# A change to a kernel

A Trainium2 kernel in raw Bass. Each change is traced through the code before it is run; then its result is given, and at the end why.

## The inputs

From the reference program:

~~~python
kernel_name = 'mk_adj_preln_d1_adj_r2_8ef8c2'
_drawn_inputs = setup_inputs
def setup_inputs(seed: int=0):
    np.random.seed(seed)
    _w = jnp.asarray
    def _rec_inputs():
        import jax
        import jax.numpy as jnp
        _gk = jax.random.key(seed)
        x = 7.22e-05 + 1 * jax.random.normal(jax.random.fold_in(_gk, 1), (32, 256, 128), jnp.float32)
        _a = jax.random.bernoulli(jax.random.fold_in(_gk, 2), 0.0078125, (32, 256, 256))
        _af = _a.astype(jnp.float32)
        adj = _af
        _nm = jnp.ones((32, 256), dtype=bool)
        nodemask = jnp.where(_nm, 1.0, 0.0).astype(jnp.float32)
        return (x, adj, nodemask)
    x, adj, nodemask = _rec_inputs()
    def _L0_gnn_setup():
        import jax, jax.numpy as jnp
        import numpy as np
        B, N, D, C, L = (64, 256, 128, 128, 5)
        EDGE_P = 0.02
        def _gru_cell(m, h, w_ih, w_hh, b_ih, b_hh):
            gi = m @ w_ih.T + b_ih
            gh = h @ w_hh.T + b_hh
            i_r, i_z, i_n = jnp.split(gi, 3, axis=-1)
            h_r, h_z, h_n = jnp.split(gh, 3, axis=-1)
            r = jax.nn.sigmoid(i_r + h_r)
            z = jax.nn.sigmoid(i_z + h_z)
            n = jnp.tanh(i_n + r * h_n)
            return (1.0 - z) * n + z * h
        key = jax.random.key(seed)
        ks = jax.random.split(key, 8)
        x = jax.random.normal(ks[0], (B, N, D), dtype=jnp.float32)
        adj = (jax.random.uniform(ks[1], (B, N, N)) < EDGE_P).astype(jnp.float32)
        mask = jnp.ones((B, N), dtype=jnp.float32)
        s = 1.0 / np.sqrt(C).astype(np.float32)
        weight = jax.random.uniform(ks[2], (L, C, C), minval=-s, maxval=s, dtype=jnp.float32)
        w_ih = jax.random.uniform(ks[3], (3 * C, C), minval=-s, maxval=s, dtype=jnp.float32)
        w_hh = jax.random.uniform(ks[4], (3 * C, C), minval=-s, maxval=s, dtype=jnp.float32)
        b_ih = jax.random.uniform(ks[5], (3 * C,), minval=-s, maxval=s, dtype=jnp.float32)
        b_hh = jax.random.uniform(ks[6], (3 * C,), minval=-s, maxval=s, dtype=jnp.float32)
        return dict(x=x, adj=adj, mask=mask, weight=weight, w_ih=w_ih, w_hh=w_hh, b_ih=b_ih, b_hh=b_hh)
    _L0_gnn_all = _L0_gnn_setup()
    _L0_gnn_in = {k: v for k, v in _L0_gnn_all.items() if k in ('weight', 'w_ih', 'w_hh', 'b_ih', 'b_hh')}
    del _L0_gnn_all
    return {'x': x, 'adj': adj, 'nodemask': nodemask, 'L0_gnn_weight': _L0_gnn_in['weight'], 'L0_gnn_w_ih': _L0_gnn_in['w_ih'], 'L0_gnn_w_hh': _L0_gnn_in['w_hh'], 'L0_gnn_b_ih': _L0_gnn_in['b_ih'], 'L0_gnn_b_hh': _L0_gnn_in['b_hh']}
def setup_inputs(seed=0):
    import zlib
    import numpy as np
    out = dict(_drawn_inputs(seed))
    spreads = {}
    factors = {}
    for name, (base, spread) in spreads.items():
        noise = np.random.default_rng([zlib.crc32(name.encode()), seed]).standard_normal(out[name].shape)
        drawn = base * np.exp(spread * noise) if base else spread * noise
        out[name] = jnp.asarray(drawn.astype(out[name].dtype))
    for name, factor in factors.items():
        out[name] = (out[name] * factor).astype(out[name].dtype)
    return out
~~~

## The kernel

This version passes the check below. Lines that stand in the diff are not repeated here, as marked.

~~~python
from contextlib import ExitStack
import concourse.bass as bass
from concourse import mybir
FP32 = mybir.dt.float32
FP16 = mybir.dt.float16
I32 = mybir.dt.int32
ALU = mybir.AluOpType
ACT = mybir.ActivationFunctionType
AX = mybir.AxisListType
B, N, D, L = 32, 256, 128, 5
G3 = 3 * D
PAIRS = B // 2
COLS = 2 * N
# ... lines 14 to 19 stand in the diff
S_A = 1.0 / 16.0
S_AGG = S_H * S_A
S_V = 2.0 ** 14
def gnn_program(nc, x, adj, nodemask, weight, w_ih, w_hh, b_ih, b_hh, out):
    x_v = x.rearrange("(t b) (k q) d -> t q (b k) d", b=2, q=128)
    adj_v = adj.rearrange("(t b) (k q) j -> t q (b k) j", b=2, q=128)
    out_v = out.rearrange("(t b) (k q) d -> t q (b k) d", b=2, q=128)
    mask_v = nodemask.rearrange("b (k q) -> (b k) q", q=128)
    ctx = ExitStack()
    with ctx:
        def sb(name, shape, dt):
            return ctx.enter_context(nc.sbuf_tensor(name, shape, dt))
        def pb(name, shape, dt=FP32):
            return ctx.enter_context(nc.psum_tensor(name, shape, dt))
        def sem(name):
            return ctx.enter_context(nc.semaphore(name))
# ... lines 36 to 42 stand in the diff
        ident = sb("ident", [128, 128], FP32)
        ident16 = sb("ident16", [128, 128], FP16)
        ones_row = sb("ones_row", [1, 128], FP32)
        minus_half = sb("minus_half", [128, CH], FP32)
        eps = sb("eps", [128, CH], FP32)
        rows = sb("rows", [70, 128], FP32)
        mask_t = sb("mask_t", [128, 2 * B], FP32)
        bias = sb("bias", [128, 6], FP32)
# ... lines 51 to 57 stand in the diff
        stats = [sb(f"stats{i}", [128, CH, 6], FP32) for i in range(2)]
        moments = [sb(f"moments{i}", [128, CH, 2], FP32) for i in range(2)]
        var_eps = [sb(f"var_eps{i}", [128, CH], FP32) for i in range(2)]
        rstd = [sb(f"rstd{i}", [128, CH], FP32) for i in range(2)]
        xn = [sb(f"xn{i}", [128, CH, D], FP32) for i in range(2)]
        agg = [sb(f"agg{i}", [128, 2, COLS], FP16) for i in range(2)]
        ru = [sb(f"ru{i}", [128, COLS], FP32) for i in range(2)]
# ... lines 65 to 77 stand in the diff
        y = [adj_in[i][:, 2:4, :].rearrange("p a c -> p (a c)") for i in range(2)]
        p_r = pb("p_r", [128, COLS])
        p_z = pb("p_z", [128, COLS])
# ... lines 81 to 93 stand in the diff
        s_ident = sem("ident_ready")
        s_ones = sem("ones_ready")
# ... lines 96 to 101 stand in the diff
        s_moments = sem("moments_ready")
        s_var = sem("var_eps_ready")
        s_rstd = sem("rstd_ready")
        s_xn = sem("xn_ready")
# ... lines 106 to 113 stand in the diff
        s_agglo = sem("agg_lo_ready")
        s_pr = sem("p_r_done")
        s_pz = sem("p_z_done")
        s_pin = sem("p_in_done")
        s_r = sem("r_ready")
        s_z = sem("z_ready")
        s_t = sem("t_ready")
        s_u = sem("u_ready")
        s_n = sem("n_ready")
        s_v = sem("v_own")
        s_zh = sem("zh_ready")
# ... lines 125 to 137 stand in the diff
            eng.wait_ge(s, count)
        def slot(s):
            return s % PAIRS if isinstance(s, int) else s & (PAIRS - 1)
# ... lines 141 to 156 stand in the diff
                for k in range(2):
                    step(i * 2 + k, LAST + 4 + k)
            for s in range(STEPS - 2, STEPS + 3):
                step(s, s)
        def first(k):
            return 0 <= k < PAIRS
        def inner(k):
            return 0 <= k < LAST
        def end(k):
            return LAST <= k < STEPS
        def real(k):
# ... lines 168 to 245 stand in the diff
                    wait(pe, s_ym, o)
                    for c in range(CH):
                        t = nc.tensor.transpose(p_x[:, c * 128:(c + 1) * 128],
# ... lines 249 to 279 stand in the diff
                    hi, lo = hT[:, slot(s), 0, :], hT[:, slot(s), 1, :]
                    ahi, alo = agg[k % 2][:, 0, :], agg[k % 2][:, 1, :]
                    def products(bank, gate, table, data, start, stop):
                        c = gate * D
                        nc.tensor.matmul(bank[:, :], table[:, 0, c:c + D], data[0], start=start, stop=False)
# ... lines 285 to 290 stand in the diff
                    products(p_r, 0, WT, (hi, lo), True, False)
                    wait(pe, s_agglo, s + 1)
                    products(p_r, 0, V, (ahi, alo), False, True).then_inc(s_pr, 1)
                    wait(pe, s_z, s)
                    products(p_z, 1, WT, (hi, lo), True, False)
                    products(p_z, 1, V, (ahi, alo), False, True).then_inc(s_pz, 1)
                    wait(pe, s_u, s)
                    products(p_in, 2, V, (ahi, alo), True, True).then_inc(s_pin, 1)
# ... lines 299 to 320 stand in the diff
                    nc.scalar.activation(hT[:, slot(o), 0, :], h[:, slot(o), :], ACT.Copy).then_inc(s_hi, 1)
# ... lines 322 to 333 stand in the diff
                if real(k + 1):
                    a = s + 1
# ... lines 336 to 349 stand in the diff
                    wait(act, s_pz, s + 1)
                    wait(act, s_hnew, s - 1)
                    nc.scalar.activation(z[k % 2][:, :], p_z[:, :], ACT.Sigmoid, bias=bias_z[:, :],
                                         scale=scales[:, 2:3]).then_inc(s_z, 1)
            run(act, step)
        @block.vector
        def _(dve):
            own = [0]
            def chained(ins):
# ... lines 359 to 436 stand in the diff
                if real(k - 1):
                    o, w = s - 1, (k - 1) % 2
                    wait(dve, s_n, o + 1)
                    nc.vector.scalar_tensor_tensor(n[w][:, :], z[w][:, :], 1.0, n[w][:, :],
                                                   ALU.subtract, ALU.mult).then_inc(s_v, 1)
                    wait(dve, s_v, o + 1)
                    wait(dve, s_zh, o + 1)
                    if end(k - 1):
                        wait(dve, s_ty, o - LAST - 1)
                        target = h_end[w]
                    else:
# ... lines 448 to 461 stand in the diff
                    nc.vector.tensor_tensor(agg[w][:, 1, :], p_agg[:, :], agg[w][:, 0, :], ALU.subtract
                                            ).then_inc(s_agglo, 1)
                if real(k):
                    if k == 0:
                        dve.wait_ge(s_bias, 2)
# ... lines 467 to 473 stand in the diff
            nc.gpsimd.memset(minus_half[:, :], -0.5)
            nc.gpsimd.memset(eps[:, :], EPS).then_inc(s_pool_own, 1)
            nc.gpsimd.memset(ident[:, :], 0.0).then_inc(s_pool_own, 1)
            pool.wait_ge(s_pool_own, 2)
            nc.gpsimd.affine_select(out=ident[:, :], in_=ident[:, :], compare_op=ALU.not_equal, fill=1.0, base=0,
                                    pattern=[[-1, 128]], channel_multiplier=1).then_inc(s_ident, 1)
# ... lines 480 to 487 stand in the diff
                    wait(pool, s_var, q + 1)
                    nc.gpsimd.tensor_tensor(rstd[w][:, :], var_eps[w][:, :], minus_half[:, :], ALU.pow
                                            ).then_inc(s_rstd, 1)
                if inner(k - 2):
                    o = s - 2
# ... lines 493 to 500 stand in the diff
                if end(k - 2):
                    o = s - 2 - LAST
                    w = k % 2
                    wait(pool, s_ym, o + 1)
                    nc.gpsimd.tensor_tensor(y[w], y[w], xs[:, slot(o), :, :].rearrange("p c d -> p (c d)"), ALU.add
                                            ).then_inc(s_y, 1)
                if real(k):
                    wait(pool, s_z, s + 1)
                    wait(pool, s_hnew, s - 1)
                    nc.gpsimd.tensor_tensor(zh[k % 2][:, :], z[k % 2][:, :], h[:, slot(s), :], ALU.mult
                                            ).then_inc(s_zh, 1)
            run(pool, step)
_INS = ["x", "adj", "nodemask", "L0_gnn_weight", "L0_gnn_w_ih", "L0_gnn_w_hh", "L0_gnn_b_ih", "L0_gnn_b_hh"]
def kernel(**inputs):
    import numpy as _np
    import concourse.bacc as _bacc
    from concourse import mybir as _mybir
    from concourse.bass_utils import run_bass_kernel_spmd as _run
    nc = _bacc.Bacc("TRN2", target_bir_lowering=False, num_devices=1)
    arrays, args = {}, []
    for name in _INS:
        a = _np.ascontiguousarray(inputs[name])
        arrays[f"in_{name}"] = a
        args.append(nc.dram_tensor(f"in_{name}", a.shape, _mybir.dt.from_np(a.dtype), kind="ExternalInput").ap())
    args.append(nc.dram_tensor("out_0", (B, N, D), FP32, kind="ExternalOutput").ap())
    gnn_program(nc, *args)
    return _run(nc, [arrays], core_ids=[0]).results[0]["out_0"]
~~~

## The check

Each version is built for the chip and then run in the instruction-level simulator with its race detector on. The run must end, and the outputs must be finite and agree with the reference within bounds. A version can fail by a data race, a semaphore race, a deadlock, NaN or inf, wrong values, a read of memory that it has not written, or a refusal by the build. The simulator fills memory that was never written with NaN and refuses most reads of bytes that still belong to an earlier tile.

## Change 1, to the kernel above

~~~diff
--- before.py
+++ after.py
@@ -14,6 +14,10 @@
 LOG_PAIRS = PAIRS.bit_length() - 1
 CH = COLS // 128
 STEPS = L * PAIRS
+PREP = 5
+RAW_PAIR = PREP + 3
+LOOP_END = (PAIRS - PREP) // 2 * 2
+X_GROUPS = [0, 2, PREP, PREP + 4, PAIRS]
 LAST = STEPS - PAIRS
 EPS = 1e-5
 S_H = 256.0
@@ -36,7 +40,7 @@
         xs = sb("xs", [128, PAIRS, CH, D], FP32)
         h = sb("h", [128, PAIRS, COLS], FP32)
         hT = sb("hT", [128, PAIRS, 2, COLS], FP16)
-        hN = sb("hN", [128, PAIRS, CH, 2, D], FP16)
+        hN = sb("hN", [128, PAIRS, 2, CH, D], FP16)
         A = sb("A", [128, PAIRS, CH, N], FP16)
         VT = sb("VT", [128, L, 2, G3], FP16)
         WT = sb("WT", [128, 2, G3], FP16)
@@ -51,7 +55,7 @@
         bias_r = sb("bias_r", [128, 1], FP32)
         bias_z = sb("bias_z", [128, 1], FP32)
         bias_hn = sb("bias_hn", [128, 1], FP32)
-        w_max = sb("w_max", [128, 2], FP32)
+        w_max = sb("w_max", [128, L + 2], FP32)
         top = sb("top", [1, 4], FP32)
         scales = sb("scales", [128, 3], FP32)
         adj_in = [sb(f"adj_in{i}", [128, CH, N], FP32) for i in range(2)]
@@ -65,13 +69,13 @@
         z = [sb(f"z{i}", [128, COLS], FP32) for i in range(2)]
         n = [sb(f"n{i}", [128, COLS], FP32) for i in range(2)]
         zh = [sb(f"zh{i}", [128, COLS], FP32) for i in range(2)]
-        raw = h[:, 8:PAIRS, :].rearrange("p a c -> p (a c)")
+        raw = h[:, RAW_PAIR:PAIRS, :].rearrange("p a c -> p (a c)")
         w_raw = raw[:, 0:640].rearrange("p (l e) -> p l e", l=L)
         ih_raw = raw[:, 640:1024].rearrange("p (g e) -> p g e", g=3)
         hh_raw = raw[:, 1024:1408].rearrange("p (g e) -> p g e", g=3)
         ihT = raw[:, 1408:1792]
         wlT = raw[:, 1792:2432].rearrange("p (l d) -> p l d", l=L)
-        raw2 = hT[:, 8:PAIRS, :, :].rearrange("p a t c -> p (a t c)").bitcast(FP32)
+        raw2 = hT[:, RAW_PAIR:PAIRS, :, :].rearrange("p a t c -> p (a t c)").bitcast(FP32)
         vf = raw2[:, 0:L * G3].rearrange("p (l f) -> p l f", l=L)
         wf = raw2[:, L * G3:(L + 1) * G3]
         h_end = [adj_in[i][:, 0:2, :].rearrange("p a c -> p (a c)") for i in range(2)]
@@ -81,13 +85,13 @@
         p_in = pb("p_in", [128, COLS])
         p_hn = pb("p_hn", [128, COLS])
         p_agg = pb("p_agg", [128, COLS])
-        p_tr = pb("p_tr", [128, CH, 2, D], FP16)
-        p_tp = pb("p_tp", [128, CH, 2, D], FP16)
         p_x = pb("p_x", [128, COLS])
-        v_banks = [p_r, p_z, p_in, p_agg, p_tr[:, :, :, :].rearrange("p c t d -> p (c t d)").bitcast(FP32)]
+        p_s0 = pb("p_s0", [128, COLS])
+        p_s1 = pb("p_s1", [128, COLS])
+        v_banks = [p_r, p_s0, p_agg, p_z, p_in]
         s_small_in = sem("small_in")
         s_w_in = [sem(f"w_in{i}") for i in range(3)]
-        s_x_in = [sem(f"x_in{i}") for i in range(2)]
+        s_x_in = [sem(f"x_in{i}") for i in range(4)]
         s_adj_in = [sem(f"adj_in_sem{i}") for i in range(2)]
         s_out = [sem(f"out_sent{i}") for i in range(2)]
         s_pool_own = sem("pool_own")
@@ -96,6 +100,7 @@
         s_dve_own = sem("dve_own")
         s_pe_setup = sem("pe_setup")
         s_setup_used = sem("setup_used")
+        s_whi = sem("weights_hi")
         s_weights = sem("weights_ready")
         s_bias = sem("bias_ready")
         s_stats_own = sem("stats_own")
@@ -106,8 +111,7 @@
         s_tx = sem("tx_done")
         s_h0hi = sem("h0_hi_ready")
         s_h0lo = sem("h0_lo_ready")
-        s_tp = sem("tp_done")
-        s_hn0 = sem("hn0_ready")
+        s_hn0 = [sem(f"hN0_ready{i}") for i in range(2)]
         s_a = sem("a_ready")
         s_agg = sem("agg_done")
         s_agghi = sem("agg_hi_ready")
@@ -125,13 +129,12 @@
         s_hnew = sem("h_new_ready")
         s_hi = sem("hi_ready")
         s_lo = sem("lo_ready")
-        s_tr = sem("tr_done")
-        s_hn = sem("hN_ready")
+        s_hn = [sem(f"hN_ready{i}") for i in range(2)]
         s_ty = sem("ty_done")
         s_ym = sem("y_masked")
         s_y = sem("y_ready")
         block = ctx.enter_context(nc.Block())
-        OWN_MAX, OWN_TOP, OWN_SCALES = 4, 9, 10
+        OWN_MAX, OWN_TOP = 4, 9
         def wait(eng, s, count):
             if isinstance(count, int) and count <= 0:
                 return
@@ -141,16 +144,16 @@
         def half(s):
             return s >> 1
         def run(eng, step):
-            for s in range(-4, 4):
+            for s in range(-PREP, 4):
                 step(s, s)
-            with eng.Fori(2, 6) as i:
+            with eng.Fori(2, LOOP_END // 2) as i:
                 for k in range(2):
                     step(i * 2 + k, 4 + k)
-            for s in range(12, 16):
+            for s in range(LOOP_END, PAIRS):
                 step(s, s)
-            with eng.Fori(8, LAST // 2) as i:
+            with eng.Fori(PAIRS // 2, LAST // 2) as i:
                 for k in range(2):
-                    step(i * 2 + k, 16 + k)
+                    step(i * 2 + k, PAIRS + k)
             for s in range(LAST, LAST + 4):
                 step(s, s)
             with eng.Fori(LAST // 2 + 2, STEPS // 2 - 1) as i:
@@ -168,78 +171,86 @@
             return 0 <= k < STEPS
         @block.sync
         def _(sp):
+            def load_x(g):
+                pairs = slice(X_GROUPS[g], X_GROUPS[g + 1])
+                sp.dma_start(xs[:, pairs, :, :].rearrange("q t c d -> q (t c) d"),
+                             x_v[pairs].rearrange("t q c d -> q (t c) d")
+                             ).then_inc(s_x_in[g], 16)
             sp.dma_start(ih_raw, w_ih.rearrange("(g f) e -> f g e", g=3)).then_inc(s_w_in[0], 16)
             sp.dma_start(w_raw, weight.rearrange("l d e -> d l e")).then_inc(s_w_in[2], 16)
-            sp.dma_start(hh_raw, w_hh.rearrange("(g f) e -> f g e", g=3)).then_inc(s_w_in[1], 16)
-            def load(q, k):
-                pair = nc.s_assert_within(q, 0, PAIRS - 1, skip_runtime_bounds_check_because="the loop ends there")
-                wait(sp, s_moments, q - 1)
-                sp.dma_start(xs[:, pair, :, :], x_v[pair]).then_inc(s_x_in[k % 2], 16)
-                wait(sp, s_a, q - 1)
-                sp.dma_start(adj_in[k % 2][:, :, :], adj_v[pair]).then_inc(s_adj_in[k % 2], 16)
-            for q in range(2):
-                load(q, q)
-            with sp.Fori(1, PAIRS // 2) as i:
-                for k in range(2):
-                    load(i * 2 + k, k)
-            def store(o, k):
-                pair = nc.s_assert_within(o, 0, PAIRS - 1, skip_runtime_bounds_check_because="the loop ends there")
-                wait(sp, s_y, o + 1)
-                sp.dma_start(out_v[pair], y[k % 2].rearrange("p (c d) -> p c d", c=CH)).then_inc(s_out[k % 2], 16)
-            with sp.Fori(0, PAIRS // 2) as i:
-                for k in range(2):
-                    store(i * 2 + k, k)
-            for k in range(2):
-                sp.wait_ge(s_out[k], 16 * (PAIRS // 2))
+            load_x(0)
+            def slot_of(s):
+                if isinstance(s, int):
+                    return slot(s)
+                return nc.s_assert_within(s - (s >> LOG_PAIRS) * PAIRS, 0, PAIRS - 1,
+                                          skip_runtime_bounds_check_because="it is s modulo PAIRS")
+            def pair_of(q):
+                return nc.s_assert_within(q, 0, PAIRS - 1, skip_runtime_bounds_check_because="the loops end there")
+            def step(s, k):
+                if k == -PREP + 1:
+                    load_x(1)
+                if k in (-2, 0):
+                    load_x(2 + (k == 0))
+                if first(k + PREP - 2):
+                    q, w = s + PREP - 2, (k + PREP - 2) % 2
+                    wait(sp, s_h0lo, q + 1)
+                    sp.dma_start_transpose(hN[:, pair_of(q), :, :, :].rearrange("p t c d -> p (t c) d"),
+                                           hT[:, pair_of(q), :, :].rearrange("p t c -> p (t c)")
+                                           ).then_inc(s_hn0[w], 16)
+                if inner(k - 2):
+                    o = s - 2
+                    wait(sp, s_lo, o + 1)
+                    sp.dma_start_transpose(hN[:, slot_of(o), :, :, :].rearrange("p t c d -> p (t c) d"),
+                                           hT[:, slot_of(o), :, :].rearrange("p t c -> p (t c)")
+                                           ).then_inc(s_hn[k % 2], 16)
+                if first(k + PREP + 1):
+                    q, w = s + PREP + 1, (k + PREP + 1) % 2
+                    wait(sp, s_a, q - 1)
+                    sp.dma_start(adj_in[w][:, :, :], adj_v[pair_of(q)]).then_inc(s_adj_in[w], 16)
+                if end(k - 2):
+                    o = s - 2 - LAST
+                    wait(sp, s_y, o + 1)
+                    sp.dma_start(out_v[pair_of(o)], y[k % 2].rearrange("p (c d) -> p c d", c=CH)
+                                 ).then_inc(s_out[k % 2], 16)
+            sp.dma_start(adj_in[0][:, :, :], adj_v[0]).then_inc(s_adj_in[0], 16)
+            run(sp, step)
+            for w in range(2):
+                sp.wait_ge(s_out[w], 16 * (PAIRS // 2))
         @block.tensor
         def _(pe):
-            pe.wait_ge(s_ident, 2)
-            pe.wait_ge(s_w_in[0], 16)
-            for g in range(3):
-                t = nc.tensor.transpose(p_r[:, g * D:(g + 1) * D], ih_raw[:, g, :], ident[:, :])
-            t.then_inc(s_pe_setup, 1)
-            pe.wait_ge(s_w_in[2], 16)
-            for l in range(L):
-                bank = p_z if l < 4 else p_in
-                c = (l % 4) * D
-                t = nc.tensor.transpose(bank[:, c:c + D], w_raw[:, l, :], ident[:, :])
-            t.then_inc(s_pe_setup, 1)
-            pe.wait_ge(s_w_in[1], 16)
-            for g in range(3):
-                t = nc.tensor.transpose(p_hn[:, g * D:(g + 1) * D], hh_raw[:, g, :], ident[:, :])
-            t.then_inc(s_pe_setup, 1)
-            pe.wait_ge(s_small_in, 48)
-            nc.tensor.transpose(p_x[:, 0:70], rows[:, :], ident[0:70, 0:70]).then_inc(s_pe_setup, 1)
-            pe.wait_ge(s_setup_used, 2)
-            for l in range(L):
-                nc.tensor.matmul(v_banks[l][:, 0:G3], wlT[:, l, :], ihT[:, :], start=True, stop=True
-                                 ).then_inc(s_pe_setup, 1)
-            pe.wait_ge(s_dve_own, OWN_MAX)
-            nc.tensor.transpose(p_hn[0:1, 384:512], w_max[:, 0:1], ident[:, :]).then_inc(s_pe_setup, 1)
-            pe.wait_ge(s_ones, 1)
-            pe.wait_ge(s_dve_own, OWN_TOP)
-            nc.tensor.matmul(p_hn[:, 384:387], ones_row[0:1, :], top[0:1, 0:3], start=True, stop=True
-                             ).then_inc(s_pe_setup, 1)
+            def setup(k):
+                if k == -PREP:
+                    pe.wait_ge(s_ident, 1)
+                    pe.wait_ge(s_w_in[0], 16)
+                    for g in range(3):
+                        t = nc.tensor.transpose(p_s0[:, g * D:(g + 1) * D], ih_raw[:, g, :], ident[:, :])
+                    t.then_inc(s_pe_setup, 1)
+                    pe.wait_ge(s_w_in[2], 16)
+                    for l in range(L):
+                        bank = p_z if l < 4 else p_in
+                        c = (l % 4) * D
+                        t = nc.tensor.transpose(bank[:, c:c + D], w_raw[:, l, :], ident[:, :])
+                    t.then_inc(s_pe_setup, 1)
+                    pe.wait_ge(s_w_in[1], 16)
+                    for g in range(3):
+                        t = nc.tensor.transpose(p_s1[:, g * D:(g + 1) * D], hh_raw[:, g, :], ident[:, :])
+                    t.then_inc(s_pe_setup, 1)
+                    pe.wait_ge(s_small_in, 48)
+                    nc.tensor.transpose(p_hn[:, 0:70], rows[:, :], ident[0:70, 0:70]).then_inc(s_pe_setup, 1)
+                    pe.wait_ge(s_setup_used, 2)
+                    for l in range(L):
+                        nc.tensor.matmul(v_banks[l][:, 0:G3], wlT[:, l, :], ihT[:, :], start=True, stop=True
+                                         ).then_inc(s_pe_setup, 1)
+                if k == -PREP + 2:
+                    pe.wait_ge(s_dve_own, OWN_MAX)
+                    nc.tensor.transpose(p_s1[0:1, 384:512], w_max[:, L + 1:L + 2], ident[:, :]
+                                        ).then_inc(s_pe_setup, 1)
+                    pe.wait_ge(s_ones, 1)
+                    pe.wait_ge(s_dve_own, OWN_TOP)
+                    nc.tensor.matmul(p_s1[:, 384:387], ones_row[0:1, :], top[0:1, 0:3], start=True, stop=True
+                                     ).then_inc(s_pe_setup, 1)
             def step(s, k):
-                if first(k + 3):
-                    q = s + 3
-                    wait(pe, s_xn, q + 1)
-                    wait(pe, s_h0hi, q)
-                    if k + 3 == 0:
-                        pe.wait_ge(s_bias, 1)
-                    for c in range(CH):
-                        t = nc.tensor.transpose(p_x[:, c * 128:(c + 1) * 128], xn[(k + 3) % 2][:, c, :], ident[:, :])
-                    t.then_inc(s_tx, 1)
-                if inner(k - 3):
-                    o = s - 3
-                    wait(pe, s_hi, o + 1)
-                    wait(pe, s_lo, o + 1)
-                    wait(pe, s_hn, o)
-                    for c in range(CH):
-                        for part in range(2):
-                            t = nc.tensor.transpose(p_tr[:, c, part, :], hT[:, slot(o), part, c * 128:(c + 1) * 128],
-                                                    ident16[:, :])
-                    t.then_inc(s_tr, 1)
+                setup(k)
                 if end(k - 2):
                     o = s - 2 - LAST
                     wait(pe, s_hnew, o + LAST + 1)
@@ -249,31 +260,29 @@
                                                 h_end[k % 2][:, c * 128:(c + 1) * 128], ident[:, :])
                     t.then_inc(s_ty, 1)
                 if real(k + 1):
-                    a = s + 1
+                    a, w = s + 1, (k + 1) % 2
                     if first(k + 1):
-                        wait(pe, s_hn0, a + 1)
+                        wait(pe, s_hn0[w], 16 * (half(a) + 1))
                         wait(pe, s_a, a + 1)
                         if k + 1 == 0:
-                            pe.wait_ge(s_weights, 1)
+                            pe.wait_ge(s_setup_used, 7)
                     else:
-                        wait(pe, s_hn, a + 1 - PAIRS)
+                        wait(pe, s_hn[w], 16 * (half(a - PAIRS) + 1))
                     wait(pe, s_agglo, a)
                     for b in range(2):
                         for m in range(4):
-                            half, part = m // 2, m % 2
-                            t = nc.tensor.matmul(p_agg[:, b * N:(b + 1) * N], hN[:, slot(a), 2 * b + half, part, :],
-                                                 A[:, slot(a), 2 * b + half, :], start=(m == 0), stop=(m == 3))
+                            hf, part = m // 2, m % 2
+                            t = nc.tensor.matmul(p_agg[:, b * N:(b + 1) * N], hN[:, slot(a), part, 2 * b + hf, :],
+                                                 A[:, slot(a), 2 * b + hf, :], start=(m == 0), stop=(m == 3))
                     t.then_inc(s_agg, 1)
-                if first(k + 2):
-                    q = s + 2
-                    wait(pe, s_h0hi, q + 1)
-                    wait(pe, s_h0lo, q + 1)
-                    wait(pe, s_hn0, q)
+                if first(k + PREP - 1):
+                    q = s + PREP - 1
+                    wait(pe, s_xn, q + 1)
+                    wait(pe, s_h0hi, q)
                     for c in range(CH):
-                        for part in range(2):
-                            t = nc.tensor.transpose(p_tp[:, c, part, :], hT[:, slot(q), part, c * 128:(c + 1) * 128],
-                                                    ident16[:, :])
-                    t.then_inc(s_tp, 1)
+                        t = nc.tensor.transpose(p_x[:, c * 128:(c + 1) * 128], xn[(k + PREP - 1) % 2][:, c, :],
+                                                ident[:, :])
+                    t.then_inc(s_tx, 1)
                 if real(k):
                     middle = PAIRS <= k < LAST
                     layer = (s >> LOG_PAIRS) if middle else k // PAIRS
@@ -285,6 +294,10 @@
                         nc.tensor.matmul(bank[:, :], table[:, 0, c:c + D], data[1], start=False, stop=False)
                         return nc.tensor.matmul(bank[:, :], table[:, 1, c:c + D], data[0], start=False, stop=stop)
                     V = VT[:, layer, :, :]
+                    if k == 0:
+                        pe.wait_ge(s_weights, 1)
+                    if k == PAIRS:
+                        pe.wait_ge(s_weights, 2)
                     wait(pe, s_t, s)
                     products(p_hn, 2, WT, (hi, lo), True, True)
                     wait(pe, s_r, s)
@@ -299,22 +312,33 @@
             run(pe, step)
         @block.scalar
         def _(act):
-            act.dma_start(rows[0:64, :], mask_v).then_inc(s_small_in, 16)
-            act.dma_start(rows[64:67, :], b_ih.rearrange("(g f) -> g f", g=3)).then_inc(s_small_in, 16)
-            act.dma_start(rows[67:70, :], b_hh.rearrange("(g f) -> g f", g=3)).then_inc(s_small_in, 16)
-            act.wait_ge(s_pe_setup, 1)
-            nc.scalar.activation(ihT[:, :], p_r[:, 0:G3], ACT.Copy).then_inc(s_setup_used, 1)
-            act.wait_ge(s_pe_setup, 2)
-            nc.scalar.activation(wlT[:, 0:4, :].rearrange("p l d -> p (l d)"), p_z[:, :], ACT.Copy)
-            nc.scalar.activation(wlT[:, 4, :], p_in[:, 0:D], ACT.Copy).then_inc(s_setup_used, 1)
-            for l in range(L):
-                act.wait_ge(s_pe_setup, 5 + l)
-                nc.scalar.activation(vf[:, l, :], v_banks[l][:, 0:G3], ACT.Copy).then_inc(s_setup_used, 1)
-            act.wait_ge(s_dve_own, OWN_SCALES)
-            act.wait_ge(s_setup_used, 7)
-            nc.scalar.activation(VT[:, :, 0, :], vf[:, :, :], ACT.Copy, scale=scales[:, 0:1])
-            nc.scalar.activation(WT[:, 0, :], wf[:, :], ACT.Copy, scale=scales[:, 1:2]).then_inc(s_setup_used, 1)
+            def setup(k):
+                if k == -PREP:
+                    act.dma_start(hh_raw, w_hh.rearrange("(g f) e -> f g e", g=3)).then_inc(s_w_in[1], 16)
+                    act.dma_start(rows[0:64, :], mask_v).then_inc(s_small_in, 16)
+                    act.dma_start(rows[64:67, :], b_ih.rearrange("(g f) -> g f", g=3)).then_inc(s_small_in, 16)
+                    act.dma_start(rows[67:70, :], b_hh.rearrange("(g f) -> g f", g=3)).then_inc(s_small_in, 16)
+                    act.wait_ge(s_pe_setup, 1)
+                    nc.scalar.activation(ihT[:, :], p_s0[:, 0:G3], ACT.Copy).then_inc(s_setup_used, 1)
+                    act.wait_ge(s_pe_setup, 2)
+                    nc.scalar.activation(wlT[:, 0:4, :].rearrange("p l d -> p (l d)"), p_z[:, :], ACT.Copy)
+                    nc.scalar.activation(wlT[:, 4, :], p_in[:, 0:D], ACT.Copy).then_inc(s_setup_used, 1)
+                    for l in range(L):
+                        act.wait_ge(s_pe_setup, 5 + l)
+                        nc.scalar.activation(vf[:, l, :], v_banks[l][:, 0:G3], ACT.Copy).then_inc(s_setup_used, 1)
+                if k == -PREP + 3:
+                    act.wait_ge(s_bias, 2)
+                    nc.scalar.activation(WT[:, 0, :], wf[:, :], ACT.Copy, scale=scales[:, 1:2])
+                    act.wait_ge(s_setup_used, 7)
+                    nc.scalar.activation(VT[:, 0, 0, :], vf[:, 0, :], ACT.Copy, scale=scales[:, 0:1]
+                                         ).then_inc(s_whi, 1)
+                if k == 0:
+                    nc.scalar.activation(VT[:, 1:L, 0, :], vf[:, 1:L, :], ACT.Copy, scale=scales[:, 0:1]
+                                         ).then_inc(s_whi, 1)
+                if k + PREP - 1 == RAW_PAIR:
+                    act.wait_ge(s_weights, 2)
             def step(s, k):
+                setup(k)
                 if inner(k - 2):
                     o = s - 2
                     wait(act, s_hnew, o + 1)
@@ -322,12 +346,10 @@
                 if real(k - 1):
                     o = s - 1
                     wait(act, s_u, o + 1)
-                    if k == 1:
-                        act.wait_ge(s_bias, 2)
                     nc.scalar.activation(n[(k - 1) % 2][:, :], ru[(k - 1) % 2][:, :], ACT.Tanh,
                                          bias=bias[:, 2:3], scale=scales[:, 2:3]).then_inc(s_n, 1)
-                if first(k + 3):
-                    q = s + 3
+                if first(k + PREP - 1):
+                    q = s + PREP - 1
                     wait(act, s_tx, q + 1)
                     nc.scalar.activation(h[:, slot(q), :], p_x[:, :], ACT.Relu, scale=S_H)
                     nc.scalar.activation(hT[:, slot(q), 0, :], p_x[:, :], ACT.Relu, scale=S_H).then_inc(s_h0hi, 1)
@@ -336,14 +358,8 @@
                     wait(act, s_agg, a + 1)
                     wait(act, s_pin, a - 1)
                     nc.scalar.activation(agg[(k + 1) % 2][:, 0, :], p_agg[:, :], ACT.Copy).then_inc(s_agghi, 1)
-                if first(k + 2):
-                    q = s + 2
-                    wait(act, s_tp, q + 1)
-                    nc.scalar.activation(hN[:, slot(q), :, :, :], p_tp[:, :, :, :], ACT.Copy).then_inc(s_hn0, 1)
                 if real(k):
                     wait(act, s_pr, s + 1)
-                    if k == 0:
-                        act.wait_ge(s_bias, 2)
                     wait(act, s_n, s - 1)
                     nc.scalar.activation(ru[k % 2][:, :], p_r[:, :], ACT.Sigmoid, bias=bias_r[:, :],
                                          scale=scales[:, 2:3]).then_inc(s_r, 1)
@@ -359,78 +375,91 @@
                 own[0] += 1
                 ins.then_inc(s_dve_own, 1)
                 dve.wait_ge(s_dve_own, own[0])
-            def setup():
-                nc.vector.memset(ones_row[:, :], 1.0).then_inc(s_ones, 1)
-                dve.wait_ge(s_pe_setup, 3)
-                nc.vector.tensor_copy(wf[:, :], p_hn[:, 0:G3]).then_inc(s_dve_own, 1)
-                own[0] += 1
-                dve.wait_ge(s_pe_setup, 4)
-                nc.vector.tensor_scalar(mask_t[:, :], p_x[:, 0:64], 1.0 / S_H, None, ALU.mult)
-                chained(nc.vector.tensor_copy(bias[:, :], p_x[:, 64:70]))
-                nc.vector.tensor_tensor(bias_r[:, :], bias[:, 0:1], bias[:, 3:4], ALU.add)
-                nc.vector.tensor_tensor(bias_z[:, :], bias[:, 1:2], bias[:, 4:5], ALU.add).then_inc(s_bias, 1)
-                dve.wait_ge(s_setup_used, 7)
-                nc.vector.tensor_reduce(w_max[:, 0:1], vf[:, :, :], AX.XY, ALU.max, apply_absolute_value=True)
-                chained(nc.vector.tensor_reduce(w_max[:, 1:2], wf[:, :], AX.X, ALU.max, apply_absolute_value=True))
-                chained(nc.vector.tensor_tensor(w_max[:, 0:1], w_max[:, 0:1], w_max[:, 1:2], ALU.max))
-                assert own[0] == OWN_MAX
-                dve.wait_ge(s_pe_setup, 10)
-                chained(nc.vector.tensor_reduce(top[:, 3:4], p_hn[0:1, 384:512], AX.X, ALU.max))
-                chained(nc.vector.tensor_scalar(top[:, 3:4].bitcast(I32), top[:, 3:4].bitcast(I32), 0x7F800000, None,
-                                                ALU.bitwise_and))
-                chained(nc.vector.tensor_scalar(top[:, 3:4], top[:, 3:4], 2.0 ** -60, 2.0 ** 100, ALU.max, ALU.min))
-                chained(nc.vector.reciprocal(top[:, 0:1], top[:, 3:4]))
-                nc.vector.tensor_scalar(top[:, 2:3], top[:, 3:4], 1.0 / (S_V * S_AGG), None, ALU.mult)
-                nc.vector.tensor_scalar(top[:, 1:2], top[:, 0:1], S_V * S_AGG / S_H, None, ALU.mult)
-                chained(nc.vector.tensor_scalar(top[:, 0:1], top[:, 0:1], S_V, None, ALU.mult))
-                assert own[0] == OWN_TOP
-                dve.wait_ge(s_pe_setup, 11)
-                chained(nc.vector.tensor_copy(scales[:, :], p_hn[:, 384:387]))
-                assert own[0] == OWN_SCALES
-                nc.vector.tensor_scalar(bias_hn[:, :], bias[:, 5:6], scales[:, 0:1], S_AGG, ALU.mult, ALU.mult
-                                        ).then_inc(s_bias, 1)
-                dve.wait_ge(s_setup_used, 8)
-                nc.vector.scalar_tensor_tensor(VT[:, :, 1, :], vf[:, :, :], scales[:, 0:1], VT[:, :, 0, :],
-                                               ALU.mult, ALU.subtract)
-                nc.vector.scalar_tensor_tensor(WT[:, 1, :], wf[:, :], scales[:, 1:2], WT[:, 0, :],
-                                               ALU.mult, ALU.subtract).then_inc(s_weights, 1)
+            def setup(k):
+                if k == -PREP:
+                    nc.vector.memset(ones_row[:, :], 1.0).then_inc(s_ones, 1)
+                if k == -PREP + 1:
+                    dve.wait_ge(s_pe_setup, 3)
+                    nc.vector.tensor_copy(wf[:, :], p_s1[:, 0:G3]).then_inc(s_dve_own, 1)
+                    own[0] += 1
+                    dve.wait_ge(s_pe_setup, 4)
+                    nc.vector.tensor_scalar(mask_t[:, :], p_hn[:, 0:64], 1.0 / S_H, None, ALU.mult)
+                    chained(nc.vector.tensor_copy(bias[:, :], p_hn[:, 64:70]))
+                    nc.vector.tensor_tensor(bias_r[:, :], bias[:, 0:1], bias[:, 3:4], ALU.add)
+                    nc.vector.tensor_tensor(bias_z[:, :], bias[:, 1:2], bias[:, 4:5], ALU.add).then_inc(s_bias, 1)
+                    nc.vector.tensor_reduce(w_max[:, L:L + 1], wf[:, :], AX.X, ALU.max, apply_absolute_value=True)
+                if k == -PREP + 2:
+                    for l in range(L):
+                        dve.wait_ge(s_setup_used, 3 + l)
+                        t = nc.vector.tensor_reduce(w_max[:, l:l + 1], vf[:, l, :], AX.X, ALU.max,
+                                                    apply_absolute_value=True)
+                    chained(t)
+                    chained(nc.vector.tensor_reduce(w_max[:, L + 1:L + 2], w_max[:, 0:L + 1], AX.X, ALU.max))
+                    assert own[0] == OWN_MAX
+                    dve.wait_ge(s_pe_setup, 10)
+                    chained(nc.vector.tensor_reduce(top[:, 3:4], p_s1[0:1, 384:512], AX.X, ALU.max))
+                    chained(nc.vector.tensor_scalar(top[:, 3:4].bitcast(I32), top[:, 3:4].bitcast(I32), 0x7F800000,
+                                                    None, ALU.bitwise_and))
+                    chained(nc.vector.tensor_scalar(top[:, 3:4], top[:, 3:4], 2.0 ** -60, 2.0 ** 100,
+                                                    ALU.max, ALU.min))
+                    chained(nc.vector.reciprocal(top[:, 0:1], top[:, 3:4]))
+                    nc.vector.tensor_scalar(top[:, 2:3], top[:, 3:4], 1.0 / (S_V * S_AGG), None, ALU.mult)
+                    nc.vector.tensor_scalar(top[:, 1:2], top[:, 0:1], S_V * S_AGG / S_H, None, ALU.mult)
+                    chained(nc.vector.tensor_scalar(top[:, 0:1], top[:, 0:1], S_V, None, ALU.mult))
+                    assert own[0] == OWN_TOP
+                    dve.wait_ge(s_pe_setup, 11)
+                    chained(nc.vector.tensor_copy(scales[:, :], p_s1[:, 384:387]))
+                    nc.vector.tensor_scalar(bias_hn[:, :], bias[:, 5:6], scales[:, 0:1], S_AGG, ALU.mult, ALU.mult
+                                            ).then_inc(s_bias, 1)
+                if k == -PREP + 3:
+                    dve.wait_ge(s_whi, 1)
+                    nc.vector.scalar_tensor_tensor(WT[:, 1, :], wf[:, :], scales[:, 1:2], WT[:, 0, :],
+                                                   ALU.mult, ALU.subtract)
+                    nc.vector.scalar_tensor_tensor(VT[:, 0, 1, :], vf[:, 0, :], scales[:, 0:1], VT[:, 0, 0, :],
+                                                   ALU.mult, ALU.subtract).then_inc(s_weights, 1)
+                if k == 1:
+                    dve.wait_ge(s_whi, 2)
+                    nc.vector.scalar_tensor_tensor(VT[:, 1:L, 1, :], vf[:, 1:L, :], scales[:, 0:1], VT[:, 1:L, 0, :],
+                                                   ALU.mult, ALU.subtract).then_inc(s_weights, 1)
             def step(s, k):
+                setup(k)
                 if real(k - 1):
                     o, w = s - 1, (k - 1) % 2
                     wait(dve, s_pin, o + 1)
                     wait(dve, s_t, o + 1)
                     nc.vector.tensor_tensor(ru[w][:, :], ru[w][:, :], p_in[:, :], ALU.add).then_inc(s_u, 1)
-                if first(k + 4):
-                    q, w = s + 4, (k + 4) % 2
-                    dve.wait_ge(s_x_in[w], 16 * (half(q) + 1))
+                if first(k + PREP):
+                    q, w = s + PREP, (k + PREP) % 2
+                    group = max(g for g in range(4) if X_GROUPS[g] <= k + PREP)
+                    dve.wait_ge(s_x_in[group], 16)
                     for c in range(CH):
                         t = nc.vector.bn_stats(stats[w][:, c, :], xs[:, slot(q), c, :])
                     t.then_inc(s_stats_own, 1)
-                if inner(k - 3):
-                    o = s - 3
-                    wait(dve, s_tr, o + 1)
-                    nc.vector.tensor_copy(hN[:, slot(o), :, :, :], p_tr[:, :, :, :]).then_inc(s_hn, 1)
                 if end(k - 2):
-                    o = s - 2 - LAST
-                    w = k % 2
+                    o, w = s - 2 - LAST, k % 2
                     wait(dve, s_ty, o + 1)
                     wait(dve, s_out[w], 16 * half(o))
-                    j = slot(o) * CH
                     nc.vector.tensor_tensor(y[w].rearrange("p (c d) -> p c d", c=CH),
                                             p_x[:, :].rearrange("p (c d) -> p c d", c=CH),
-                                            mask_t[:, bass.ds(j, CH)].unsqueeze(2).to_broadcast([128, CH, D]),
-                                            ALU.mult).then_inc(s_ym, 1)
-                if first(k + 3):
-                    q, w = s + 3, (k + 3) % 2
-                    dve.wait_ge(s_adj_in[w], 16 * (half(q) + 1))
-                    if first(k + 4):
+                                            mask_t[:, bass.ds(slot(o) * CH, CH)].unsqueeze(2)
+                                            .to_broadcast([128, CH, D]), ALU.mult).then_inc(s_ym, 1)
+                if first(k + PREP - 1):
+                    q, w = s + PREP - 1, (k + PREP - 1) % 2
+                    wait(dve, s_rstd, q + 1)
+                    wait(dve, s_tx, q - 1)
+                    for c in range(CH):
+                        t = nc.vector.tensor_scalar(xn[w][:, c, :], xs[:, slot(q), c, :], moments[w][:, c, 0:1],
+                                                    rstd[w][:, c:c + 1], ALU.subtract, ALU.mult)
+                    t.then_inc(s_xn, 1)
+                    wait(dve, s_adj_in[w], 16 * (half(q) + 1))
+                    if first(k + PREP):
                         wait(dve, s_stats_own, q + 2)
                     nc.vector.tensor_scalar(A[:, slot(q), :, :], adj_in[w][:, :, :], 0.0, S_A,
                                             ALU.not_equal, ALU.mult).then_inc(s_a, 1)
-                if first(k + 4):
-                    q, w = s + 4, (k + 4) % 2
-                    if k + 4 == 0:
-                        wait(dve, s_stats_own, 1)
+                if first(k + PREP):
+                    w = (k + PREP) % 2
+                    if k + PREP == 0:
+                        dve.wait_ge(s_stats_own, 1)
                     for c in range(CH):
                         t = nc.vector.bn_aggr(moments[w][:, c, :], stats[w][:, c, :])
                     t.then_inc(s_moments, 1)
@@ -448,14 +477,6 @@
                         target = h[:, slot(o), :]
                     nc.vector.scalar_tensor_tensor(target, n[w][:, :], -S_H, zh[w][:, :],
                                                    ALU.mult, ALU.add).then_inc(s_hnew, 1)
-                if first(k + 4):
-                    q, w = s + 4, (k + 4) % 2
-                    wait(dve, s_rstd, q + 1)
-                    wait(dve, s_tx, q - 1)
-                    for c in range(CH):
-                        t = nc.vector.tensor_scalar(xn[w][:, c, :], xs[:, slot(q), c, :], moments[w][:, c, 0:1],
-                                                    rstd[w][:, c:c + 1], ALU.subtract, ALU.mult)
-                    t.then_inc(s_xn, 1)
                 if real(k + 1):
                     a, w = s + 1, (k + 1) % 2
                     wait(dve, s_agghi, a + 1)
@@ -467,7 +488,6 @@
                     wait(dve, s_r, s + 1)
                     nc.vector.scalar_tensor_tensor(ru[k % 2][:, :], p_hn[:, :], bias_hn[:, :], ru[k % 2][:, :],
                                                    ALU.add, ALU.mult).then_inc(s_t, 1)
-            setup()
             run(dve, step)
         @block.gpsimd
         def _(pool):
@@ -480,8 +500,8 @@
             pool.wait_ge(s_ident, 1)
             nc.gpsimd.tensor_copy(ident16[:, :], ident[:, :]).then_inc(s_ident, 1)
             def step(s, k):
-                if first(k + 4):
-                    q, w = s + 4, (k + 4) % 2
+                if first(k + PREP):
+                    q, w = s + PREP, (k + PREP) % 2
                     wait(pool, s_moments, q + 1)
                     nc.gpsimd.tensor_tensor(var_eps[w][:, :], moments[w][:, :, 1], eps[:, :], ALU.add
                                             ).then_inc(s_var, 1)
@@ -493,8 +513,8 @@
                     wait(pool, s_hi, o + 1)
                     nc.gpsimd.tensor_tensor(hT[:, slot(o), 1, :], h[:, slot(o), :], hT[:, slot(o), 0, :],
                                             ALU.subtract).then_inc(s_lo, 1)
-                if first(k + 3):
-                    q = s + 3
+                if first(k + PREP - 1):
+                    q = s + PREP - 1
                     wait(pool, s_h0hi, q + 1)
                     nc.gpsimd.tensor_tensor(hT[:, slot(q), 1, :], h[:, slot(q), :], hT[:, slot(q), 0, :],
                                             ALU.subtract).then_inc(s_h0lo, 1)
~~~

### Trace

1. The diff, hunk by hunk.
 - Constants: PREP=5, RAW_PAIR=8, LOOP_END=10, X_GROUPS=[0,2,5,9,16].
 - `hN` goes from (CH,2,D) to (2,CH,D); `w_max` gets 7 columns; `raw`/`raw2` start at pair 8, as before.
 - PSUM: `p_tr`, `p_tp` go; `p_s0`, `p_s1` come; `v_banks` is reordered.
 - Semaphores: four `s_x_in`, a new `s_whi`, and `s_hn0[2]`, `s_hn[2]`, now fed by DMA; `s_tp`, `s_tr` go.
 - `run`: starts at -5, loop 4..9, then 10..15.
 - SP: grouped x loads, DMA transposes hT to hN, adj loads and stores, in `step` but for x group 0 and the first adj load.
 - PE, ACT, DVE: setup is split over k; p_x work moves to q=s+4; the hN copies go. Pool shifts by one.

2. PSUM space. p_r, p_z, p_in, p_hn, p_agg, p_x, p_s0, p_s1 are eight banks of 2048 bytes. The removed pair were 4*2*128*2 = 2048 bytes each. It fits exactly. SBUF grows by 20 bytes a partition in `w_max`.

3. Setup banks. p_s0 holds ih transposes, p_z and p_in the weights, p_s1 hh, p_hn rows. Are V products written over unread data? PE waits `s_setup_used` 2, after ACT copied p_s0, p_z and p_in. p_r and p_agg were empty. p_s1[0:1,384:512] is written after OWN_MAX, behind the wf copy. PE waits `s_setup_used` 7 before agg(0), which covers every V bank. p_hn is next written behind `s_weights` 1, after DVE read it. Closed.

4. Counts. DVE own: wf copy 1, bias 2, `chained(t)` 3, the w_max reduce 4 = OWN_MAX. Top: reduce 5, and 6, clamp 7, reciprocal 8, scale 9 = OWN_TOP. `w_max[:, L:L+1]` reads wf behind own count 2 and is read behind own count 3, issued later. `s_setup_used` is 2+5=7. `s_pe_setup` is 4, 9, 10, 11. `s_bias` 2 follows the scales copy; ACT waits for it at k=-2 before using scales. Closed.

5. Is raw storage overwritten early? raw takes 2432 floats, h pairs 8..12. vf and wf take 2304 floats, hT pairs 8..12. ACT first writes pair 8 at q=s+4=8, k=4. `if k + PREP - 1 == RAW_PAIR: act.wait_ge(s_weights, 2)` holds it until DVE has finished at k=1. That DVE instruction waits `s_whi` 2, from ACT at k=0, so there is no cycle. PE waits `s_weights` 1 at k=0 (layer 0 only) and 2 at k=16. Closed.

6. Ranges. DVE stats q=s+5: s=-5 gives 0, s=9 gives 14, s=10 gives 15. Loop bodies k=4,5 choose group 3 for q=9..14, which is right; k=3 gives q=8, group 2. Loads: group 1 at SP step -4 (needed at DVE -3), group 2 at -2 (needed at 0), group 3 at 0 (needed at 4). Adj q=s+6: 1 at -5 through 15 at 9. Transposes q=s+3: 0 at -3 through 15 at 12. The x rearrangement merges: the t stride is four times the k stride. All in bounds.

7. First trips for a deadlock. DVE -5: stats 0, moments 0; Pool -5: rstd 0. DVE -4: setup, xn 0, A 0, moments 1. PE -4: tx 0; ACT -4: h0hi 0; Pool -4: h0lo 0. PE -3 setup waits own 4, then 9, both from DVE -3. ACT -2 waits s_bias 2. DVE -2 waits s_whi 1. SP -3 waits h0lo 1, and its adj load s_a 2. PE -1 wants hN(0), issued at SP -3. No cycle.

8. xn, moments, rstd reuse. xn(q) waits `s_tx` q-1, so tx(q-2) is done. Pool's rstd(q+2) needs moments(q+2), issued by DVE after xn(q), and completions on VectorE follow its FIFO. adj_in(q) waits `s_a` q-1, so A(q-2) is done. Closed.

9. DMA transpose operands: fp16, 128 partitions, SBUF destination, issued from SP; the Trainium skill's DMA page asks for two bytes and HWDGE. Input hT is [128,1024], output [128,8,128] with block j = part*4+chunk. PE reads `hN[:, slot(a), part, 2 * b + hf, :]`, the same order. ACT issues only plain DMAs, so there is one transposing stream. Whether the builder takes the register-held pair index cannot be settled here. Contents of hN are safe against overwriting: transpose(o) needs lo(o), after hnew(o), after agg(o).

10. Semaphores of the transposes. SP does `.then_inc(s_hn0[w], 16)`; PE does `wait(pe, s_hn0[w], 16 * (half(a) + 1))`. Can transposes q=0 and q=2, both on s_hn0[0], be in flight together? The second is issued at SP step -1 after `wait(sp, s_h0lo, q + 1)` = 3. That comes from Pool step -2, from h0hi 3, from ACT, from tx(2) at PE step -2. PE waits for transpose 0 only at step -1, in agg(0), which is later in its program. SP's earlier waits are s_h0lo 1 and 2, and s_a up to 3, which come from DVE reading adj_in. None observes transpose 0's completion. So both can be outstanding.

11. What the wait for 16 then means. The DMA page of the Trainium skill says that each engine adds its own +1, that completion is not FIFO per issuing engine, and that two DMAs in flight on one semaphore let a wait pass before the first has landed. PE can pass 16 with a mix of increments from q=0 and q=2 and read an unfinished hN(0).

12. Does a middle trip close it? Transpose q is issued at SP step q-3; tx(q) is PE step q-4, and PE's wait for hN(q-2) is at PE step q-3. In step s, agg(s+1) precedes tx(s+4), so h0lo(q) implies agg(q-3) only. SP's s_lo wait in step q-4 is for o=q-6, earlier still. Never ordered, for q=2 to 15.

13. `s_hn[k % 2]` is looser. Transpose o is issued at SP step o+2 behind `wait(sp, s_lo, o + 1)`; PE waits for it at a=o+16. Transposes 0 and 2 are issued at SP steps 2 and 4, and PE first waits for either at step 15. Several increments of one parity can be outstanding at once.

14. Was the discipline there elsewhere? The old x load waited `s_moments, q - 1` although every xs pair has its own slot; that wait could serve only to retire the x_in of q-2. The new x groups have one semaphore each, adj is held by s_a, and a store by s_out through y. The transposes lack such a wait. The fault stands.

15. Weighing. Banks, counts, raw storage and ranges close. The open points are the builder's view of the DMA transpose, and the shared completion semaphores. The latter hold on the printed lines at the first reuse, q=2 against PE's wait for 16. The forecast is a semaphore race on s_hn0[0]; it would pass only if the detector took same-queue DMA completions as ordered.

Verdict before the run: it fails with a semaphore race (chance of passing: 21 in 100).

### Result

The version failed with a semaphore race.

~~~text
SemaphoreRace: SP (I-70) increments semaphore 129:hN0_ready0 from 16 to 32 and is not ordered after PE (I-338)'s wait for it >= 16, which can be met by SP (I-61) (incremented it to 16) and also by this update: on hardware the wait may pass after either.
~~~

## Why change 1 failed

Another version passed the same check. Against the failing version:

~~~diff
--- before.py
+++ after.py
@@ -194,12 +194,14 @@
                 if first(k + PREP - 2):
                     q, w = s + PREP - 2, (k + PREP - 2) % 2
                     wait(sp, s_h0lo, q + 1)
+                    wait(sp, s_hn0[w], 16 * half(q))
                     sp.dma_start_transpose(hN[:, pair_of(q), :, :, :].rearrange("p t c d -> p (t c) d"),
                                            hT[:, pair_of(q), :, :].rearrange("p t c -> p (t c)")
                                            ).then_inc(s_hn0[w], 16)
                 if inner(k - 2):
                     o = s - 2
                     wait(sp, s_lo, o + 1)
+                    wait(sp, s_hn[k % 2], 16 * half(o))
                     sp.dma_start_transpose(hN[:, slot_of(o), :, :, :].rearrange("p t c d -> p (t c) d"),
                                            hT[:, slot_of(o), :, :].rearrange("p t c -> p (t c)")
                                            ).then_inc(s_hn[k % 2], 16)
~~~

Transposes q=0 and q=2 both do `.then_inc(s_hn0[w], 16)` on `hN0_ready0`. PE's first `wait(pe, s_hn0[w], 16 * (half(a) + 1))` asks for 16. SP issues transpose 2 at step -1 after `wait(sp, s_h0lo, q + 1)` = 3. That count comes from Pool at step -2, through ACT, from PE's p_x transposes at step -2, and PE waits for hN(0) only at step -1. Nothing SP has waited for shows that transpose 0 landed. So the update from 16 to 32 (I-70) is unordered with the wait that I-61 was meant to meet, as the message says.

The repair adds `wait(sp, s_hn0[w], 16 * half(q))`: 16 before q=2, 32 before q=4, so one transpose per semaphore is in flight. `wait(sp, s_hn[k % 2], 16 * half(o))` does the same for the later layers. Both cure the fault.

The rule is in the message and in the DMA page: up to 16 engines each post +1, so two DMAs in flight can fill a count of 16 before the first has landed. A chip would be harmed too: PE could read an unfinished hN(0). Not run on a chip.

The trace in hindsight. Step 10 decided it, with the orders recounted correctly: transpose 2 leaves at SP step -1 and PE first waits at its own step -1. Steps 11 and 12 gave the rule and the general trip. Step 13 named a second instance on `s_hn`; the message does not report it, and the passing version has the added wait there, so it is cured. Step 9 left open whether the builder takes the transpose with a register-held pair index; the pass of the repaired version, which keeps those operands, settles that for build and simulator. Step 15's doubt, whether same-queue DMA completions count as ordered, is settled by the message for these two transposes on one semaphore: they do not. Step 14 inferred the purpose of the old x wait; no run shows it.

To carry over. When an engine copy is replaced by DMAs that share a completion semaphore by parity, check that the issuing queue has itself seen, directly or through others, the previous DMA of that parity complete before it issues the next; a double-buffered semaphore alone does not ensure it.
